# GPSIMD gather loop: semaphore pacing between groups of indirect row gathers in the attention phase

A Trainium2 kernel in raw Bass, reviewed for correctness before it was run.

## The reference

~~~python
import numpy as np
import jax
import jax.numpy as jnp
def _softmax(x, axis=-1):
    return jax.nn.softmax(x, axis=axis)
def _gelu(x):
    return jax.nn.gelu(x, approximate=True)
def _silu(x):
    return jax.nn.silu(x)
def _sigmoid(x):
    return jax.nn.sigmoid(x)
def _layernorm(x, axis=-1, eps=1e-05):
    m = jnp.mean(x, axis=axis, keepdims=True)
    v = jnp.var(x, axis=axis, keepdims=True)
    return (x - m) / jnp.sqrt(v + eps)
def _scatter_add(tgt, idx, src, axis=0):
    return tgt.at[idx].add(src)
def _segment_sum(src, seg, n):
    return jax.ops.segment_sum(src, seg, n)
kernel_name = 'mk_audio_tower_d1_tok_audfeat256_r4_81ca60'
def setup_inputs(seed: int=0):
    np.random.seed(seed)
    _w = jnp.asarray
    def _rec_inputs():
        import jax
        import jax.numpy as jnp
        _rk = jax.random.key(seed)
        x = 7.22013e-05 + 1.00017 * jax.random.normal(jax.random.fold_in(_rk, 1), (16, 750, 64), jnp.float32)
        return x
    x = _rec_inputs()
    def _L0_tok_setup():
        import jax, jax.numpy as jnp
        import numpy as np
        B, T, D = (8, 1024, 64)
        N_RECUR = 2
        TW = 15
        STRIDE = 2
        key = jax.random.key(seed)
        ks = jax.random.split(key, 8)
        glorot = (2.0 / (D + D)) ** 0.5
        X = jax.random.normal(ks[0], (B, T, D), dtype=jnp.float32)
        W_in = jax.random.normal(ks[1], (N_RECUR, D, D), dtype=jnp.float32) * glorot
        b_in = jax.random.normal(ks[2], (N_RECUR, D), dtype=jnp.float32) * 0.05
        W_out = jax.random.normal(ks[3], (N_RECUR, D, D), dtype=jnp.float32) * glorot
        b_out = jax.random.normal(ks[4], (N_RECUR, D), dtype=jnp.float32) * 0.05
        core_diag = jnp.ones((D,), dtype=jnp.float32)
        conv_filter = jax.random.normal(ks[5], (TW,), dtype=jnp.float32) * (2.0 / (TW + 1)) ** 0.5
        return {'X': X, 'W_in': W_in, 'b_in': b_in, 'W_out': W_out, 'b_out': b_out, 'core_diag': core_diag, 'conv_filter': conv_filter, 'stride': STRIDE}
    _L0_tok_all = _L0_tok_setup()
    _L0_tok_in = {k: v for k, v in _L0_tok_all.items() if k in ('W_in', 'b_in', 'W_out', 'b_out', 'core_diag', 'conv_filter')}
    del _L0_tok_all
    def _L0_attn_setup():
        import jax, jax.numpy as jnp
        import numpy as np
        B, S, D = (32, 512, 64)
        LN_EPS = 1e-05
        def layer_norm(x, g, b):
            mu = jnp.mean(x, axis=-1, keepdims=True)
            var = jnp.mean(jnp.square(x - mu), axis=-1, keepdims=True)
            return (x - mu) * jax.lax.rsqrt(var + LN_EPS) * g + b
        def gru_scan(x, w_ih, w_hh, b_ih, b_hh):
            H = w_hh.shape[1]
            xp = jnp.einsum('bsd,hd->bsh', x, w_ih) + b_ih
            xp = jnp.swapaxes(xp, 0, 1)
            h0 = jnp.zeros((x.shape[0], H), x.dtype)
            def step(h, xt):
                gh = h @ w_hh.T + b_hh
                r = jax.nn.sigmoid(xt[:, :H] + gh[:, :H])
                z = jax.nn.sigmoid(xt[:, H:2 * H] + gh[:, H:2 * H])
                n = jnp.tanh(xt[:, 2 * H:] + r * gh[:, 2 * H:])
                h_new = (1.0 - z) * n + z * h
                return (h_new, h_new)
            _, ys = jax.lax.scan(step, h0, xp)
            return jnp.swapaxes(ys, 0, 1)
        key = jax.random.key(seed)
        ks = jax.random.split(key, 16)
        s = 1.0 / np.sqrt(D)
        u = lambda k, shape: jax.random.uniform(k, shape, jnp.float32, -s, s)
        return {'x': jax.random.normal(ks[0], (B, S, D), jnp.float32), 'ln_g': jnp.ones((D,), jnp.float32), 'ln_b': jnp.zeros((D,), jnp.float32), 'fwd_w_ih': u(ks[1], (3 * D, D)), 'fwd_w_hh': u(ks[2], (3 * D, D)), 'fwd_b_ih': u(ks[3], (3 * D,)), 'fwd_b_hh': u(ks[4], (3 * D,)), 'rev_w_ih': u(ks[5], (3 * D, D)), 'rev_w_hh': u(ks[6], (3 * D, D)), 'rev_b_ih': u(ks[7], (3 * D,)), 'rev_b_hh': u(ks[8], (3 * D,)), 'gate_w': u(ks[9], (D, 2 * D)), 'gate_b': u(ks[10], (D,)), 'out_w': u(ks[11], (D, D)), 'out_b': u(ks[12], (D,))}
    _L0_attn_all = _L0_attn_setup()
    _L0_attn_in = {k: v for k, v in _L0_attn_all.items() if k in ('ln_g', 'ln_b', 'fwd_w_ih', 'fwd_w_hh', 'fwd_b_ih', 'fwd_b_hh', 'rev_w_ih', 'rev_w_hh', 'rev_b_ih', 'rev_b_hh', 'gate_w', 'gate_b', 'out_w', 'out_b')}
    del _L0_attn_all
    def _L0_ffn_setup():
        import jax, jax.numpy as jnp
        import numpy as np
        DIM = 64
        HEADS = 8
        NUM_KEYS = 64
        NUM_KV = NUM_KEYS ** 2
        PK_TOPK = 16
        FINAL_TOPK = 16
        DIM_KEY = DIM // 2
        P = 2
        def _pk(x, Wq_pk, pk_keys):
            b, n, _ = x.shape
            q = (x @ Wq_pk).reshape(b, n, P, HEADS, DIM_KEY).transpose(2, 0, 1, 3, 4)
            sim = jnp.einsum('pbnhd,pkhd->pbnhk', q, pk_keys)
            scores, idx = jax.lax.top_k(sim, PK_TOPK)
            idx0 = idx[0]
            idx1 = idx[1] * NUM_KEYS
            index = (idx0[..., :, None] + idx1[..., None, :]).reshape(b, n, HEADS, PK_TOPK * PK_TOPK)
            score = (scores[0][..., :, None] + scores[1][..., None, :]).reshape(b, n, HEADS, PK_TOPK * PK_TOPK)
            final_scores, pk_idx = jax.lax.top_k(score, FINAL_TOPK)
            final_indices = jnp.take_along_axis(index, pk_idx, axis=-1)
            final_scores = jax.nn.softmax(final_scores, axis=-1)
            return (final_scores, final_indices)
        key = jax.random.key(seed)
        ks = jax.random.split(key, 7)
        b, n = (2, 256)
        std = 0.02
        x = jax.random.normal(ks[0], (b, n, DIM), dtype=jnp.float32)
        Wq_pk = jax.random.normal(ks[1], (DIM, P * HEADS * DIM_KEY), dtype=jnp.float32) * std
        pk_keys = jax.random.normal(ks[2], (P, NUM_KEYS, HEADS, DIM_KEY), dtype=jnp.float32) * std
        Wq = jax.random.normal(ks[3], (DIM, HEADS * DIM), dtype=jnp.float32) * std
        keys_table = jax.random.normal(ks[4], (NUM_KV * HEADS, DIM), dtype=jnp.float32) * std
        values_table = jax.random.normal(ks[5], (NUM_KV * HEADS, DIM), dtype=jnp.float32) * std
        Wo = jax.random.normal(ks[6], (DIM * HEADS, DIM), dtype=jnp.float32) * std
        return {'x': x, 'Wq_pk': Wq_pk, 'pk_keys': pk_keys, 'Wq': Wq, 'keys_table': keys_table, 'values_table': values_table, 'Wo': Wo}
    _L0_ffn_all = _L0_ffn_setup()
    _L0_ffn_in = {k: v for k, v in _L0_ffn_all.items() if k in ('Wq_pk', 'pk_keys', 'Wq', 'keys_table', 'values_table', 'Wo')}
    del _L0_ffn_all
    return {'x': x, 'L0_tok_W_in': _L0_tok_in['W_in'], 'L0_tok_b_in': _L0_tok_in['b_in'], 'L0_tok_W_out': _L0_tok_in['W_out'], 'L0_tok_b_out': _L0_tok_in['b_out'], 'L0_tok_core_diag': _L0_tok_in['core_diag'], 'L0_tok_conv_filter': _L0_tok_in['conv_filter'], 'L0_attn_ln_g': _L0_attn_in['ln_g'], 'L0_attn_ln_b': _L0_attn_in['ln_b'], 'L0_attn_fwd_w_ih': _L0_attn_in['fwd_w_ih'], 'L0_attn_fwd_w_hh': _L0_attn_in['fwd_w_hh'], 'L0_attn_fwd_b_ih': _L0_attn_in['fwd_b_ih'], 'L0_attn_fwd_b_hh': _L0_attn_in['fwd_b_hh'], 'L0_attn_rev_w_ih': _L0_attn_in['rev_w_ih'], 'L0_attn_rev_w_hh': _L0_attn_in['rev_w_hh'], 'L0_attn_rev_b_ih': _L0_attn_in['rev_b_ih'], 'L0_attn_rev_b_hh': _L0_attn_in['rev_b_hh'], 'L0_attn_gate_w': _L0_attn_in['gate_w'], 'L0_attn_gate_b': _L0_attn_in['gate_b'], 'L0_attn_out_w': _L0_attn_in['out_w'], 'L0_attn_out_b': _L0_attn_in['out_b'], 'L0_ffn_Wq_pk': _L0_ffn_in['Wq_pk'], 'L0_ffn_pk_keys': _L0_ffn_in['pk_keys'], 'L0_ffn_Wq': _L0_ffn_in['Wq'], 'L0_ffn_keys_table': _L0_ffn_in['keys_table'], 'L0_ffn_values_table': _L0_ffn_in['values_table'], 'L0_ffn_Wo': _L0_ffn_in['Wo']}
def reference(x, L0_tok_W_in, L0_tok_b_in, L0_tok_W_out, L0_tok_b_out, L0_tok_core_diag, L0_tok_conv_filter, L0_attn_ln_g, L0_attn_ln_b, L0_attn_fwd_w_ih, L0_attn_fwd_w_hh, L0_attn_fwd_b_ih, L0_attn_fwd_b_hh, L0_attn_rev_w_ih, L0_attn_rev_w_hh, L0_attn_rev_b_ih, L0_attn_rev_b_hh, L0_attn_gate_w, L0_attn_gate_b, L0_attn_out_w, L0_attn_out_b, L0_ffn_Wq_pk, L0_ffn_pk_keys, L0_ffn_Wq, L0_ffn_keys_table, L0_ffn_values_table, L0_ffn_Wo):
    import jax
    import jax.numpy as jnp
    def _L0_tok_ref(X, W_in, b_in, W_out, b_out, core_diag, conv_filter, stride):
        import jax, jax.numpy as jnp
        import numpy as np
        B, T, D = (8, 1024, 64)
        N_RECUR = 2
        TW = 15
        STRIDE = 2
        out = X
        for i in range(W_in.shape[0]):
            out = jnp.tanh(out @ W_in[i] + b_in[i])
        out = jnp.abs(core_diag)[None, None, :] * out * out
        n = W_out.shape[0]
        for i in range(n):
            out = jnp.tanh(out @ W_out[n - 1 - i] + b_out[n - 1 - i])
        tw = conv_filter.shape[0]
        pad = tw // 2
        out = jnp.pad(out, ((0, 0), (pad, pad), (0, 0)))
        d = out.shape[-1]
        kernel = jnp.broadcast_to(conv_filter[:, None, None], (tw, 1, d))
        out_pool = jax.lax.conv_general_dilated(out, kernel, window_strides=(stride,), padding='VALID', dimension_numbers=('NWC', 'WIO', 'NWC'), feature_group_count=d)
        return out_pool
    def _L0_attn_ref(x, ln_g, ln_b, fwd_w_ih, fwd_w_hh, fwd_b_ih, fwd_b_hh, rev_w_ih, rev_w_hh, rev_b_ih, rev_b_hh, gate_w, gate_b, out_w, out_b):
        import jax, jax.numpy as jnp
        import numpy as np
        B, S, D = (32, 512, 64)
        LN_EPS = 1e-05
        def layer_norm(x, g, b):
            mu = jnp.mean(x, axis=-1, keepdims=True)
            var = jnp.mean(jnp.square(x - mu), axis=-1, keepdims=True)
            return (x - mu) * jax.lax.rsqrt(var + LN_EPS) * g + b
        def gru_scan(x, w_ih, w_hh, b_ih, b_hh):
            H = w_hh.shape[1]
            xp = jnp.einsum('bsd,hd->bsh', x, w_ih) + b_ih
            xp = jnp.swapaxes(xp, 0, 1)
            h0 = jnp.zeros((x.shape[0], H), x.dtype)
            def step(h, xt):
                gh = h @ w_hh.T + b_hh
                r = jax.nn.sigmoid(xt[:, :H] + gh[:, :H])
                z = jax.nn.sigmoid(xt[:, H:2 * H] + gh[:, H:2 * H])
                n = jnp.tanh(xt[:, 2 * H:] + r * gh[:, 2 * H:])
                h_new = (1.0 - z) * n + z * h
                return (h_new, h_new)
            _, ys = jax.lax.scan(step, h0, xp)
            return jnp.swapaxes(ys, 0, 1)
        residual = x
        xn = layer_norm(x, ln_g, ln_b)
        fwd_out = gru_scan(xn, fwd_w_ih, fwd_w_hh, fwd_b_ih, fwd_b_hh)
        rev_out = gru_scan(xn[:, ::-1], rev_w_ih, rev_w_hh, rev_b_ih, rev_b_hh)[:, ::-1]
        g = jax.nn.sigmoid(jnp.concatenate([fwd_out, rev_out], axis=-1) @ gate_w.T + gate_b)
        combined = g * fwd_out + (1.0 - g) * rev_out
        out = combined @ out_w.T + out_b
        return out + residual
    def _L0_ffn_ref(x, Wq_pk, pk_keys, Wq, keys_table, values_table, Wo):
        import jax, jax.numpy as jnp
        import numpy as np
        DIM = 64
        HEADS = 8
        NUM_KEYS = 64
        NUM_KV = NUM_KEYS ** 2
        PK_TOPK = 16
        FINAL_TOPK = 16
        DIM_KEY = DIM // 2
        P = 2
        def _pk(x, Wq_pk, pk_keys):
            b, n, _ = x.shape
            q = (x @ Wq_pk).reshape(b, n, P, HEADS, DIM_KEY).transpose(2, 0, 1, 3, 4)
            sim = jnp.einsum('pbnhd,pkhd->pbnhk', q, pk_keys)
            scores, idx = jax.lax.top_k(sim, PK_TOPK)
            idx0 = idx[0]
            idx1 = idx[1] * NUM_KEYS
            index = (idx0[..., :, None] + idx1[..., None, :]).reshape(b, n, HEADS, PK_TOPK * PK_TOPK)
            score = (scores[0][..., :, None] + scores[1][..., None, :]).reshape(b, n, HEADS, PK_TOPK * PK_TOPK)
            final_scores, pk_idx = jax.lax.top_k(score, FINAL_TOPK)
            final_indices = jnp.take_along_axis(index, pk_idx, axis=-1)
            final_scores = jax.nn.softmax(final_scores, axis=-1)
            return (final_scores, final_indices)
        b, n, d = x.shape
        q = (x @ Wq).reshape(b, n, HEADS, DIM) * DIM ** (-0.5)
        kv_scores, indices = _pk(x, Wq_pk, pk_keys)
        offsets = jnp.arange(HEADS, dtype=indices.dtype) * NUM_KV
        ind = indices + offsets[None, None, :, None]
        k = jnp.einsum('bnhk,bnhkd->bnhd', kv_scores, keys_table[ind])
        v = jnp.einsum('bnhk,bnhkd->bnhd', kv_scores, values_table[ind])
        sim = jnp.einsum('bihd,bjhd->bhij', q, k)
        neg = -jnp.finfo(sim.dtype).max
        causal = jnp.tril(jnp.ones((n, n), dtype=bool))
        sim = jnp.where(causal, sim, neg)
        attn = jax.nn.softmax(sim, axis=-1)
        out = jnp.einsum('bhij,bjhd->bhid', attn, v)
        out = out.transpose(0, 2, 1, 3).reshape(b, n, HEADS * DIM)
        return out @ Wo
    h = _L0_tok_ref(x, L0_tok_W_in, L0_tok_b_in, L0_tok_W_out, L0_tok_b_out, L0_tok_core_diag, L0_tok_conv_filter, 2)
    h = h + _L0_attn_ref(_layernorm(h, axis=-1), L0_attn_ln_g, L0_attn_ln_b, L0_attn_fwd_w_ih, L0_attn_fwd_w_hh, L0_attn_fwd_b_ih, L0_attn_fwd_b_hh, L0_attn_rev_w_ih, L0_attn_rev_w_hh, L0_attn_rev_b_ih, L0_attn_rev_b_hh, L0_attn_gate_w, L0_attn_gate_b, L0_attn_out_w, L0_attn_out_b)
    h = h + _L0_ffn_ref(_layernorm(h, axis=-1), L0_ffn_Wq_pk, L0_ffn_pk_keys, L0_ffn_Wq, L0_ffn_keys_table, L0_ffn_values_table, L0_ffn_Wo)
    return h
_drawn_inputs = setup_inputs
def setup_inputs(seed=0):
    import zlib
    import numpy as np
    out = dict(_drawn_inputs(seed))
    spreads = {'L0_tok_core_diag': (1.0, 0.2), 'L0_attn_ln_g': (1.0, 0.6), 'L0_attn_ln_b': (0.0, 0.558)}
    factors = {'L0_attn_fwd_w_hh': 2.907,
     'L0_attn_fwd_b_ih': 5.897,
     'L0_attn_fwd_b_hh': 8.0,
     'L0_attn_rev_w_hh': 3.361,
     'L0_attn_rev_b_ih': 4.79,
     'L0_attn_rev_b_hh': 8.0,
     'L0_attn_gate_b': 8.0,
     'L0_ffn_Wq_pk': 8.0,
     'L0_ffn_pk_keys': 8.0,
     'L0_ffn_Wq': 64.0,
     'L0_ffn_keys_table': 64.0,
     'L0_ffn_values_table': 8.0,
     'L0_ffn_Wo': 8.0}
    for name, (base, spread) in spreads.items():
        noise = np.random.default_rng([zlib.crc32(name.encode()), seed]).standard_normal(out[name].shape)
        drawn = base * np.exp(spread * noise) if base else spread * noise
        out[name] = jnp.asarray(drawn.astype(out[name].dtype))
    for name, factor in factors.items():
        out[name] = (out[name] * factor).astype(out[name].dtype)
    return out
~~~

## The kernel before

This version passed the check below.

Parts that the change does not touch are left out, as marked.

~~~python
from contextlib import ExitStack
import numpy as np
import concourse.bass as bass
from concourse import mybir
ALU = mybir.AluOpType
ACT = mybir.ActivationFunctionType
AX_X = mybir.AxisListType.X
F32 = mybir.dt.float32
U32 = mybir.dt.uint32
B, T_IN, D = 16, 750, 64
TAPS, STRIDE = 15, 2
T = (T_IN - 1) // STRIDE + 1
PAD = TAPS // 2
PAIRS = B // 2
H, K, NK = 8, 16, 64
TT = 125
NT = T // TT
BLK = T_IN // TT
EPS = 1e-5
LOWEST = -3.0e38
HIGHEST = 3.0e38
HK = H * K
SEGMENTS = []
# ... lines 24 to 29 left out
CAND = sum(na * nb for _, na, nb in SEGMENTS)
PAIR_ROWS = (TT + 1) // 2
GROUP = 7
NG = -(-PAIR_ROWS // GROUP)
GROUPS = [range(g * GROUP, min((g + 1) * GROUP, PAIR_ROWS)) for g in range(NG)]
GH = 4
DH = H - GH
CHUNKS = NK * NK // 128
HALF = CHUNKS // 2
STEPS = DH * HALF
PIECE = 8
SLOTS = 4
HEADS = NT * H
LEN = 15
FIELDS = [
# ... lines 45 to 48 left out
EARLY = [
# ... lines 50 to 53 left out
HALVES = [("pick", CHUNKS * 128), ("moves", 16 * 128), ("drop", 2 * 128), ("iota_keys", NK * K), ("ident", 128), ("rank", K)]
WIDTH = sum(w for _, w in FIELDS)
EARLY_WIDTH = sum(w for _, w in EARLY)
HALVES_WIDTH = sum(w for _, w in HALVES)
V_BTOK, V_CORE, V_LNG, V_LNB, V_FILT = 0, 4, 5, 6, 7
V_GATEB = V_FILT + TAPS
V_OUTB = V_GATEB + 1
V_EPS = V_OUTB + 1
# ... lines 62 to 67 left out
def build(nc, x, pack, early, halves, table, dense, minus, out):
    hu = nc.dram_tensor("rows_in", (2, B, D, T), F32).ap()
    with ExitStack() as ctx:
        cst = ctx.enter_context(nc.sbuf_tensor("cst", [128, WIDTH], F32))
        keymat = ctx.enter_context(nc.sbuf_tensor("keymat", [68, 1024], F32))
        ps = ctx.enter_context(nc.psum_tensor("ps", [128, 8, 512], F32))
        col = fields(cst, FIELDS)
        with ExitStack() as until_mix:
            hist = until_mix.enter_context(nc.sbuf_tensor("hist", [128, T, B], F32))
            resall = until_mix.enter_context(nc.sbuf_tensor("resall", [128, PAIRS, T], F32))
            with ExitStack() as until_gru:
                def sb(name, shape):
                    return until_gru.enter_context(nc.sbuf_tensor(name, shape, F32))
# ... lines 81 to 90 left out
def token_mixer(nc, x, packs, csts, col, core, steps, resall, ps):
    vec = col["vecs"]
    with ExitStack() as ctx:
        def sb(name, shape):
            return [ctx.enter_context(nc.sbuf_tensor(f"{name}{u}", shape, F32)) for u in range(2)]
        def sem(name):
            return [ctx.enter_context(nc.semaphore(f"a_{name}{u}")) for u in range(2)]
# ... lines 98 to 109 left out
        s_cst, s_setup = (ctx.enter_context(nc.semaphore(n)) for n in ("a_consts_loaded", "a_setup_done"))
# ... lines 111 to 273 left out
def gru(nc, col, steps, states, ps):
    N = 2 * B
    FIRST = 8
    chunks = T // LEN
    assert chunks * LEN == T and chunks % 2 == 1
    with ExitStack() as ctx:
        def sb(name, shape, dt=F32):
            return ctx.enter_context(nc.sbuf_tensor(name, shape, dt))
        def sem(name):
            return ctx.enter_context(nc.semaphore(name))
# ... lines 284 to 302 left out
        BIAS_LINKS = 11
# ... lines 304 to 410 left out
        @block.gpsimd
        def _(pool):
            nc.gpsimd.nop().then_inc(s_kept, 2)
            def step(s, q, j, more):
                k = (q * LEN + j) % 2
                pool.wait_ge(s_st, s + 2)
                pool.sem_inc(s_passed, 1)
                nc.gpsimd.tensor_copy(states[:, bass.ds(s, 1), :].rearrange("p o b -> p (o b)"), after[:, k, 1::2]).then_inc(s_kept, 1)
            run(pool, step)
def turn_and_fold(nc, col, states, hist, keymat, ps):
    with nc.semaphore("b_key_product") as s_mm, nc.semaphore("b_copied") as s_cp, nc.Block() as block:
# ... lines 422 to 437 left out
def mix(nc, col, hist, resall, hu, ps):
    vec = col["vecs"]
    with ExitStack() as ctx:
        def sb(name, shape):
            return ctx.enter_context(nc.sbuf_tensor(name, shape, F32))
        def sem(name):
            return ctx.enter_context(nc.semaphore(name))
# ... lines 445 to 450 left out
        sd = sb("sd", [128, 2, T])
        s_gp, s_g, s_dp, s_m1, s_m2 = (sem(n) for n in ("m_gate_product", "m_gate", "m_diff_product", "m_gated", "m_mixed"))
        s_op, s_h, s_mp, s_c, s_q = (sem(n) for n in ("m_out_product", "m_h", "m_mean", "m_centred", "m_squared"))
        s_vp, s_sd, s_r, s_u = (sem(n) for n in ("m_variance", "m_deviation", "m_inverted", "m_u"))
# ... lines 455 to 467 left out
        def _(pe):
# ... lines 469 to 471 left out
            for i in range(PAIRS + 3):
                if i < PAIRS:
                    if i >= 2:
                        pe.wait_ge(s_g, i - 1)
                    both(i % 2, "gate", i).then_inc(s_gp, 1)
                    if i >= 1:
# ... lines 478 to 499 left out
        def _(act):
            for i in range(PAIRS + 3):
                if i < PAIRS:
                    act.wait_ge(s_gp, i + 1)
                    nc.scalar.activation(gate[:, i, :], ps[:, i % 2, 0:T], ACT.Sigmoid,
                                         bias=vec[:, V_GATEB:V_GATEB + 1]).then_inc(s_g, 1)
                if 0 <= i - 2 < PAIRS:
                    p = i - 2
# ... lines 508 to 519 left out
        def _(dve):
            for i in range(PAIRS + 3):
                if i < PAIRS:
                    dve.wait_ge(s_g, i + 1)
                    dve.wait_ge(s_dp, i + 1)
                    nc.vector.tensor_tensor(mixed[:, i, :], gate[:, i, :], ps[:, 2, 0:T], ALU.mult).then_inc(s_m1, 1)
# ... lines 526 to 544 left out
SLICES = [
# ... lines 546 to 553 left out
SHARE = 3.55
ITEMS = [(h, c) for h in (7, 0, 1, 2, 3, 4, 5, 6) for c in range(NT)]
OLD = 5 * NT
SIM_AT = [2 + m * 7 // 3 for m in range(len(ITEMS))]
TURN_AT = [at + 4 for at in SIM_AT]
QUERY_AT = {4: 12, 6: 24, 0: 46, 2: 48}
VALUE_AT = {h: SIM_AT[3 * k] + 1 for k, h in enumerate((7, 0, 1, 2, 3, 4, 5, 6))}
EAT_AT = [u * 56 // (NT * NG) for u in range(NT * NG)]
AHEAD = 4
PART_AT = {1: 3, 2: 19, 3: 35, 0: 48}
# ... lines 564 to 612 left out
    units = [{key: at for at, key in sorted(bank[which].items(), reverse=True)} for which in range(2)]
    return dve, act, units
def present(key, kind):
    name, i = key
    front = name in ("score", "score2", "rank", "turn") or name == "part" and i < 2
    if kind == "prologue":
        return front
    if kind == "epilogue":
        return name in ("sim", "turn_probs") and i < OLD or name == "value" and i in (7, 0, 1, 2, 3)
    if front:
        return kind != "last"
    if kind == "first":
        return not (name in ("sim", "turn_probs") and i < OLD or name == "value" and i in (7, 0, 1, 2, 3))
    return True
def ordinals(units):
    tables = []
    for first in units:
        table = {}
        for kind in ("prologue", "first", "mid", "last", "epilogue"):
            keys = [key for key, at in sorted(first.items(), key=lambda x: x[1]) if present(key, kind)]
            table[kind] = {key: i + 1 for i, key in enumerate(keys)}
        tables.append(table)
    return tables
def attention(nc, cst, keymat, halves, table, dense, minus, hu, out, ps):
    ident = cst["ident"]
    dve_at, act_at, units = places()
    order = ordinals(units)
    size = [{kind: len(table[kind]) for kind in table} for table in order]
    assert max(dve_at.values()) < STEPS and max(max(first.values()) for first in units) < STEPS - 1
    assert all(units[1]["turn", c] >= max(at for first in units for (name, u), at in first.items() if name == "eat" and u // NG == c)
               for c in range(NT))
    query_order = {h: i for i, h in enumerate(sorted(range(0, H, 2), key=lambda h: units[0]["query", h]))}
    value_order = {h: i for i, h in enumerate(sorted(range(H), key=lambda h: units[0]["value", h]))}
    with ExitStack() as ctx:
        BF16 = mybir.dt.bfloat16
        def sb(name, shape, dt=F32):
            return ctx.enter_context(nc.sbuf_tensor(name, shape, dt))
        def sem(name):
            return ctx.enter_context(nc.semaphore(name))
        rows = sb("rows", [128, PAIR_ROWS, 2 * D])
        wmat = sb("wmat", [128, NT, PAIR_ROWS, 8])
        idxT = sb("idxT", [128, NT, PAIR_ROWS], U32)
        kvT = sb("kvT", [128, H, T])
        kvg = sb("kvg", [128, GH, T])
        vout = sb("vout", [TT, H, NT, D])
        kdup = sb("kdup", [68, DH, 2, NK])
        kpart = sb("kpart", [68, DH, 2, 4, NK // 2])
        parts = sb("parts", [128, 2, 2, T], BF16)
        left = sb("left", [128, 2, T])
        dtab = sb("dtab", [128, SLOTS, PIECE * 128])
        half = sb("half", [128, HALVES_WIDTH], BF16)
        ex = sb("ex", [128, 2, 2, T])
        w = sb("w", [128, 2, 2, T])
        u_front, u_dense = sb("u_front", [68, T]), sb("u_dense", [68, T])
        h_now = sb("h_now", [128, T])
        rank_front, rank_dense = sb("rank_front", [128, DH, T], BF16), sb("rank_dense", [128, DH, T], BF16)
        sc = sb("sc", [TT, 16, NK])
        top = sb("top", [TT, 16, K])
        topi = sb("topi", [TT, 16, K], U32)
        topf = sb("topf", [TT, 2, GH, K])
        topb = sb("topb", [TT, 2, DH, K], BF16)
        cs = sb("cs", [TT, H, CAND])
        ci = sb("ci", [TT, GH, CAND])
        fin = sb("fin", [TT, H, K])
        posi = sb("posi", [TT, GH, K], U32)
        posf = sb("posf", [TT, GH, K])
        hot = sb("hot", [TT, 2, K, CAND])
        idxf = sb("idxf", [TT, GH, K])
        idxd = sb("idxd", [TT, 2, GH, K])
        ew = sb("ew", [TT, H, K])
        ewd = sb("ewd", [TT, 2, GH, K])
        esum = sb("esum", [TT, H])
        einv = sb("einv", [TT, GH])
        lnz = sb("lnz", [TT, DH])
        mz = sb("mz", [TT, 68])
        sel = sb("sel", [TT, DH, CAND])
        more = sb("more", [TT, DH, 4])
        wgt = sb("wgt", [TT, DH, 2, K], BF16)
        eq = sb("eq", [TT, 2, NK, K], BF16)
        eq4 = sb("eq4", [TT, DH, 2, NK, 4], BF16)
        qt = sb("qt", [128, H, T])
        sm = sb("sm", [TT, 2, T])
        prob = sb("prob", [TT, 2, T])
        probT = sb("probT", [TT, 2, T])
        dg = sb("dg", [TT, 2, TT])
        mx = sb("mx", [TT, 3, len(ITEMS)])
        osb = sb("osb", [TT, NT, D])
        hv = fields(half, HALVES)
        pick = hv["pick"].rearrange("p (c k) -> p c k", c=CHUNKS)
        moves = hv["moves"].rearrange("p (r b k) -> p r b k", r=8, b=2)
        drop = hv["drop"].rearrange("p (b k) -> p b k", b=2)
        s_pt, s_hi, s_mid, s_lo = (sem(n) for n in ("d_part_product", "d_part_high", "d_part_middle", "d_part_low"))
        s_kdup, s_blank = sem("d_keys_placed"), sem("c_unused_rows_zeroed")
        s_half, s_passed = sem("c_halves_loaded"), sem("c_passed")
        s_row, s_h = sem("c_rows_loaded"), sem("c_residual_loaded")
        s_piece = [sem(f"c_piece_loaded{i}") for i in range(SLOTS)]
        s_cur = sem("c_row_promoted")
        s_X, s_D, s_ex, s_w, s_main, s_acc = (sem(n) for n in ("d_exponent", "d_rank_sum", "d_exp", "d_weight", "d_product", "d_head_copied"))
        s_empty = [sem("c_bank5_emptied"), sem("c_bank6_emptied")]
        s_fs, s_fs2, s_fk = sem("c_score_product"), sem("c_score_product2"), sem("c_scores_used")
        s_fd = sem("c_front_vector_chain")
        s_few, s_fexp, s_es, s_ln = sem("c_exponents_ready"), sem("c_exponentials"), sem("c_sums_ready"), sem("c_sums_logged")
        s_eq, s_rk = sem("c_rank_ones"), sem("c_rank_product")
        s_fi, s_ft, s_um, s_fT = sem("c_indices_and_weights"), sem("c_turned"), sem("c_max_rows_copied"), sem("c_turned_copied")
        s_g = [sem(f"c_gathered{g}") for g in range(NG)]
        s_rf, s_kg = sem("c_row_slots_used"), sem("c_kv_promoted")
        s_av, s_aq = sem("c_vout_product"), sem("c_q_product")
        s_s, s_e, s_ri, s_dg, s_tp = (sem(n) for n in ("c_sim", "c_exp", "c_sum_inverted", "c_scaled_identity", "c_probs_turned"))
        s_o, s_osb, s_out = sem("c_out_summed"), sem("c_out_copied"), sem("c_out_stored")
        block = ctx.enter_context(nc.Block())
        def run(eng, front, promote, begin, step):
            for p in range(STEPS):
                front(p, "prologue", 0, 0)
            begin(0, "prologue")
            def batch(n, kind):
                for p in range(STEPS):
                    step(p, kind, n)
                    if p == 1:
                        promote(n, "prologue" if kind == "first" else "mid")
                    if kind != "last":
                        front(p, kind, n + 1, n * NT + NT)
            batch(0, "first")
            with eng.Fori(0, B - 2) as i:
                batch(i + 1, "mid")
            batch(B - 1, "last")
            for p in range(TURN_AT[OLD] + 1):
                step(p, "epilogue", B)
        def nothing(*_):
            pass
        def is_first(f, upto):
            return isinstance(f, int) and f < upto
        def emptied(which, kind, n, key, before=0):
            sz = size[which]
            after_first = sz["prologue"] + sz["first"]
            rank = order[which][kind][key] - before
            if kind == "prologue":
                return rank
            if kind == "first":
                return sz["prologue"] + rank
            if kind == "epilogue":
                return after_first + (B - 2) * sz["mid"] + sz["last"] + rank
            return n * sz["mid"] + (after_first - sz["mid"] + rank)
        def items(at, p, kind):
            return [m for m in range(len(ITEMS)) if at[m] == p and present(("sim", m), kind)]
        def count(n, m):
            return n * len(ITEMS) + (m - OLD)
        def here(which, p, kind):
            return [key for key, at in units[which].items() if at == p and present(key, kind)]
        def settle(eng):
            eng.sem_inc(s_passed, 1)
        @block.sync
        def _(sp):
            def row(b):
                sp.dma_start(u_front[0:64, :], hu[1, bass.ds(b, 1)].rearrange("o d t -> (o d) t")).then_inc(s_row, 16)
            def piece(i):
                h, part = i // 4, slice((i % 4) * PIECE * 128, (i % 4 + 1) * PIECE * 128)
                sp.dma_start(dtab[:, i % SLOTS, :], dense[h, :, part]).then_inc(s_piece[i % SLOTS], 16)
            def store(n):
                sp.wait_ge(s_osb, n)
                dst = out[bass.ds(n - 1, 1)].rearrange("o (c t) d -> t (o c) d", c=NT)
                sp.dma_start(dst, osb[:]).then_inc(s_out, 16)
            def batch(n, kind):
                sp.wait_ge(s_cur, n + 1)
                sp.dma_start(h_now[0:64], hu[0, bass.ds(n, 1)].rearrange("o d t -> (o d) t")).then_inc(s_h, 16)
                if kind != "last":
                    sp.wait_ge(s_X, n * STEPS + AHEAD)
                    row(n + 1)
                for i in range(4 * DH):
                    if i == 11 and kind != "first":
                        store(n)
                    if not (kind == "last" and i + SLOTS >= 4 * DH):
                        sp.wait_ge(s_main, n * STEPS + 4 * (i + 1))
                        piece((i + SLOTS) % (4 * DH))
            sp.dma_start(kdup[64:68], minus.rearrange("r h (j k) -> r h j k", j=2)).then_inc(s_kdup, 16)
            row(0)
            for i in range(SLOTS):
                piece(i)
            batch(0, "first")
            with sp.Fori(0, B - 2) as i:
                batch(i + 1, "mid")
            batch(B - 1, "last")
            store(B)
            sp.wait_ge(s_out, 16 * (B + 1))
        @block.gpsimd
        def _(pool):
            for blank in (u_front[64:68], keymat[64:68], kpart[64:68], h_now[64:128], qt[64:128]):
                nc.gpsimd.memset(blank, 0.0).then_inc(s_blank, 1)
            pool.dma_start(half[:], halves[:]).then_inc(s_half, 16)
            with pool.Fori(0, B) as n:
                for c in range(NT):
                    pool.wait_ge(s_fT, n * NT + (c + 1))
                    for g in range(NG):
                        pool.wait_ge(s_rf, n * (NT * NG) + (c * NG + g + 1))
                        settle(pool)
                        for t in GROUPS[g]:
                            nc.gpsimd.indirect_dma_start(
                                out=rows[:, t, :], out_offset=None, in_=table[:, :],
                                in_offset=bass.IndirectOffsetOnAxis(ap=idxT[:, c, t:t + 1], axis=0),
                            ).then_inc(s_g[g], 16)
                        share = 16 * len(GROUPS[g])
                        pool.wait_ge(s_g[g], n * (NT * share) + (c + 1) * share)
        @block.tensor
        def _(pe):
            def mm(out_, lhsT, rhs, start=True, stop=True, open_bank=False):
                return nc.tensor.matmul(out_, lhsT, rhs, start=start, stop=stop, skip_group_check=open_bank)
            nc.tensor.nop().then_inc(s_rf, NG)
            pe.wait_ge(s_half, 16)
            pe.wait_ge(s_kdup, 16 + 4)
            pe.wait_ge(s_blank, 5)
            def free(which, kind, n, key):
                if not (kind == "prologue" and order[which][kind][key] == 1):
                    pe.wait_ge(s_empty[which], emptied(which, kind, n, key, before=1))
            def front(p, kind, b, f0):
                n = b - 1
                for which in range(2):
                    for key in here(which, p, kind):
                        name, c = key
                        f = f0 + c
                        if name == "score":
                            free(0, kind, n, key)
                            pe.wait_ge(s_row, b * 16 + 16)
                            mm(ps[0:TT, 5, :], u_front[:, c * TT:(c + 1) * TT], keymat[:, 0:512]).then_inc(s_fs, 1)
                        if name == "score2":
                            free(1, kind, n, key)
                            pe.wait_ge(s_row, b * 16 + 16)
                            mm(ps[0:TT, 6, :], u_front[:, c * TT:(c + 1) * TT], keymat[:, 512:1024]).then_inc(s_fs2, 1)
                        if name == "part" and c < 2:
                            part(c, kind, n)
                        if name == "rank":
                            free(1, kind, n, key)
                            pe.wait_ge(s_eq, f + 1)
                            for h in range(DH):
                                for a in range(4):
                                    last = mm(ps[:, 6, h * TT:(h + 1) * TT], eq4[:, h, :, :, a].rearrange("p s k -> p (s k)"),
                                              hv["ident"][0:TT, 0:TT], start=(a == 0), stop=(a == 3))
                            last.then_inc(s_rk, 1)
                        if name == "turn":
                            free(1, kind, n, key)
                            pe.wait_ge(s_fi, f + 1)
                            nc.tensor.transpose(ps[0:68, 6, 0:TT], mz[:], ident[0:TT, 0:TT])
                            nc.tensor.transpose(ps[:, 6, 128:128 + TT], idxd[:].rearrange("p s h k -> p (s h k)"), ident[0:TT, 0:TT])
                            nc.tensor.transpose(ps[:, 6, 256:256 + TT], ewd[:].rearrange("p s h k -> p (s h k)"),
                                                ident[0:TT, 0:TT]).then_inc(s_ft, 1)
            def exponent(n, p):
                h, half, r = p // HALF, p % HALF // 8, p % 8
                if r == 0:
                    pe.wait_ge(s_lo, n * (2 * DH) + (2 * h + half + 1))
                if p == AHEAD:
                    pe.wait_ge(s_cur, n + 1)
                if not (isinstance(n, int) and n == 0 and p == 0):
                    pe.wait_ge(s_ex, n * STEPS + p)
                u = u_front if p < AHEAD else u_dense
                for j in range(2):
                    if r == 0 and half == 1:
                        mm(ps[:, j, 0:T], drop[:, j, :], parts[:, h % 2, 0, :], start=False, stop=True, open_bank=True)
                    if r == 0 and half == 0:
                        mm(ps[:, j, 0:T], kdup[:, h].rearrange("p j k -> p (j k)"), u[:, :], start=True, stop=True, open_bank=True)
                    last = mm(ps[:, j, 0:T], moves[:, r, j, :], parts[:, h % 2, half, :], start=False, stop=True, open_bank=True)
                last.then_inc(s_X, 1)
            def part(i, kind, n):
                h, half = i // 2, i % 2
                free(half, kind, n, ("part", i))
                if h == 0:
                    pe.wait_ge(s_row, n * 16 + 32)
                    pe.wait_ge(s_um, n * NT + NT + 2)
                else:
                    pe.wait_ge(s_cur, n + 1)
                u = u_front if h == 0 else u_dense
                mm(ps[:, 5 + half, 0:T], kpart[:, h, half].rearrange("p a k -> p (a k)"), u[:, :]).then_inc(s_pt, 1)
            def ranks(n, p):
                if not (isinstance(n, int) and n == 0 and p == 0):
                    pe.wait_ge(s_w, n * STEPS + p)
                rank = rank_front if p < AHEAD else rank_dense
                for j in range(2):
                    last = mm(ps[:, 2 + j, 0:T], pick[:, (p % HALF) * 2 + j, :], rank[:, p // HALF, :])
                last.then_inc(s_D, 1)
            def product(n, p):
                if p % 4 == 0:
                    pe.wait_ge(s_piece[p // 4 % SLOTS], n * (16 * DH) + 16 * (p // 4 // SLOTS + 1))
                pe.wait_ge(s_w, n * STEPS + (p + 1))
                if p % HALF == 0:
                    pe.wait_ge(s_acc, n * DH + (p // HALF + 1))
                for j in range(2):
                    at = (p % 4) * 2 + j
                    last = mm(ps[:, 4, 0:T], dtab[:, (p // 4) % SLOTS, at * 128:(at + 1) * 128], w[:, p % 2, j, :],
                              start=(p % HALF == 0 and j == 0), stop=(p % HALF == HALF - 1 and j == 1))
                last.then_inc(s_main, 1)
            def gathered(u, kind, n):
                c, g = u // NG, u % NG
                which = 0 if ("eat", u) in units[0] else 1
                free(which, kind, n, ("eat", u))
                if g == 0:
                    pe.wait_ge(s_fT, n * NT + (c + 1))
                share = 16 * len(GROUPS[g])
                pe.wait_ge(s_g[g], n * (NT * share) + (c + 1) * share)
                for i, t in enumerate(GROUPS[g]):
                    last = mm(ps[:, 5 + which, i * 8:(i + 1) * 8], rows[:, t, :], wmat[:, c, t, :])
                last.then_inc(s_rf, 1)
            def kv_ready(h, n):
                if h == H - 1:
                    pe.wait_ge(s_acc, n * DH + 1)
                elif h >= GH:
                    pe.wait_ge(s_acc, n * DH + (h - GH + 2))
                else:
                    pe.wait_ge(s_kg, n)
            def query(h, kind, n):
                free(0, kind, n, ("query", h))
                settle(pe)
                mm(ps[:, 5, 0:T], cst["wq"][0:68, h * D:(h + 2) * D], u_dense[:, :]).then_inc(s_aq, 1)
            def value(h, kind, n):
                free(0, kind, n, ("value", h))
                kv_ready(h, n)
                for c in range(NT):
                    last = mm(ps[0:TT, 5, c * D:(c + 1) * D], kvT[:, h, c * TT:(c + 1) * TT],
                              cst["wo"][:, h * D:(h + 1) * D])
                last.then_inc(s_av, 1)
            def sim(m, kind, n):
                h, c = ITEMS[m]
                free(0, kind, n, ("sim", m))
                kv_ready(h, n)
                mm(ps[0:TT, 5, 0:(c + 1) * TT], qt[:, h, c * TT:(c + 1) * TT], kvT[:, h, 0:(c + 1) * TT]).then_inc(s_s, 1)
            def turn_probs(m, kind, n):
                h, c = ITEMS[m]
                free(1, kind, n, ("turn_probs", m))
                pe.wait_ge(s_dg, count(n, m) + 1)
                for j in range(c + 1):
                    last = mm(ps[0:TT, 6, j * TT:(j + 1) * TT], prob[:, m % 2, j * TT:(j + 1) * TT], dg[:, m % 2, :])
                last.then_inc(s_tp, 1)
            def weigh(m, kind, n):
                h, c = ITEMS[m]
                pe.wait_ge(s_empty[1], emptied(1, kind, n, ("turn_probs", m)))
                if c == 0:
                    pe.wait_ge(s_empty[0], emptied(0, kind, n, ("value", h)))
                if m == OLD:
                    pe.wait_ge(s_h, n * 16 + 16)
                    if kind != "first":
                        pe.wait_ge(s_osb, n)
                    mm(ps[0:TT, 7, 0:NT * D], cst["causal"][:, 0:TT], cst["wq"][:, 0:NT * D], start=True, stop=False)
                    for j in range(NT):
                        mm(ps[0:TT, 7, j * D:(j + 1) * D], h_now[:, j * TT:(j + 1) * TT], ident[:, 0:D], start=False, stop=False)
                for j in range(c + 1):
                    last = mm(ps[0:TT, 7, c * D:(c + 1) * D], probT[:, m % 2, j * TT:(j + 1) * TT], vout[:, h, j, :],
                              start=False, stop=(m == OLD - 1 and j == c))
                if m == OLD - 1:
                    last.then_inc(s_o, 1)
            def ready(b, kind):
                pe.wait_ge(s_row, b * 16 + 16)
                pe.wait_ge(s_um, b * NT + NT)
                pe.wait_ge(s_empty[1], emptied(1, kind, b - 1, ("rank", NT - 1)))
            def begin(b, kind):
                ready(b, kind)
                exponent(b, 0)
                ranks(b, 0)
            def step(p, kind, n):
                following = (n, p + 1) if p + 1 < STEPS else (n + 1, 0)
                dense = kind != "epilogue" and not (kind == "last" and p + 1 == STEPS)
                if dense:
                    if p + 1 == STEPS:
                        ready(n + 1, kind)
                    exponent(*following)
                if p >= 1 and kind != "epilogue":
                    product(n, p - 1)
                if p == 0 and kind != "first":
                    product(n - 1, STEPS - 1)
                if dense:
                    ranks(*following)
                for name, i in here(0, p, kind) + here(1, p, kind):
                    if name == "sim":
                        sim(i, kind, n)
                    if name == "query":
                        query(i, kind, n)
                    if name == "value":
                        value(i, kind, n)
                    if name == "turn_probs":
                        turn_probs(i, kind, n)
                    if name == "part" and i >= 2:
                        part(i, kind, n)
                    if name == "eat":
                        gathered(i, kind, n)
                for m in items(TURN_AT, p - 1, kind):
                    weigh(m, kind, n)
            run(pe, front, nothing, begin, step)
        @block.scalar
        def _(act):
            def part_high(i, n):
                h, half = i // 2, i % 2
                at = 2 * DH if h == 0 else 0
                act.wait_ge(s_pt, n * (2 * DH) + (at + i + 1))
                before = n * STEPS + ((HALF * (h - 2) + STEPS * (h == 0)) + 8 * half + 9 - half)
                if not (isinstance(before, int) and before <= 0):
                    act.wait_ge(s_X, before)
                nc.scalar.copy(parts[:, h % 2, half, :], ps[:, 5 + half, 0:T]).then_inc(s_hi, 1)
            def part_middle(i, kind, n):
                h, half = i // 2, i % 2
                act.wait_ge(s_empty[half], emptied(half, kind, n, ("part", i)))
                nc.scalar.copy(parts[64:128, h % 2, half, :], left[64:128, half, :]).then_inc(s_mid, 1)
            def front(p, kind, b, f0):
                n = b - 1
                for key in here(0, p - 1, kind) + here(1, p - 1, kind):
                    if key[0] == "part" and key[1] < 2:
                        part_high(key[1], n)
# ... lines 1014 to 1076 left out
            def softmax(m, kind, n):
                J = (ITEMS[m][1] + 1) * TT
# ... lines 1079 to 1086 left out
            def turn_probs(m, n):
                J = (ITEMS[m][1] + 1) * TT
# ... lines 1089 to 1125 left out
        def _(dve):
# ... lines 1127 to 1138 left out
            LINKS = 42
# ... lines 1140 to 1357 left out
            def mask(m, kind, n):
                c = ITEMS[m][1]
                J = (c + 1) * TT
# ... lines 1361 to 1383 left out
def kernel(**inputs):
# ... lines 1385 to 1393 left out
    args = [nc.dram_tensor(name, a.shape, mybir.dt.from_np(a.dtype), kind="ExternalInput").ap()
            for name, a in arrays.items()]
    result = nc.dram_tensor("out_dram", (B, T, D), F32, kind="ExternalOutput").ap()
# ... lines 1397 to 1399 left out
def pack_constants(inputs):
# ... lines 1401 to 1441 left out
    f["lastbias"] = low(np.tile(w["tok_b_out"][0], 6)[None])
# ... lines 1443 to 1497 left out
~~~

## The change

The GPSIMD stream gathers key/value rows with indirect DMAs, seven per group, nine groups per chunk and three chunks per batch entry. The change lets GPSIMD start on the next group while the tail of the current one is still landing, so the DMA queue does not run empty between groups. The consumer on TensorE still waits for the whole group before it multiplies the rows.

~~~diff
--- before.py
+++ after.py
@@ -809,9 +809,9 @@
                                 out=rows[:, t, :], out_offset=None, in_=table[:, :],
                                 in_offset=bass.IndirectOffsetOnAxis(ap=idxT[:, c, t:t + 1], axis=0),
                             ).then_inc(s_g[g], 16)
                         share = 16 * len(GROUPS[g])
-                        pool.wait_ge(s_g[g], n * (NT * share) + (c + 1) * share)
+                        pool.wait_ge(s_g[g], n * (NT * share) + (c * share + share - 16))
         @block.tensor
         def _(pe):
             def mm(out_, lhsT, rhs, start=True, stop=True, open_bank=False):
                 return nc.tensor.matmul(out_, lhsT, rhs, start=start, stop=stop, skip_group_check=open_bank)
~~~

## The check

The check is the build for the chip, then a run in the instruction-level simulator with its race detector on. The run must end, and the outputs must be finite and agree with the reference within bounds. The ways it can end:

A. it passes
B. a data race: two accesses to the same memory (SBUF, PSUM or DRAM) that nothing orders, a PSUM bank conflict among them
C. a semaphore race: a wait that different increments can meet, or an increment or clear that is not ordered with a wait and can change what the wait sees
D. deadlock or hang: instructions wait on each other for ever, whether the build finds the cycle, the simulator stops, or the run times out
E. NaN or inf turns up in an output or on the way
F. wrong values: finite, but they differ from the reference by more than the check allows
G. a read of memory that was never written or still holds another tile's data, or an access out of bounds
H. the build refuses the kernel: no space, an operand or instruction that the hardware rules do not allow, or a check of the builder such as low-precision accumulation
I. the chip stops the program with an error

## The review, before the run

Sizes first. T = 375, NT = 3, PAIR_ROWS = 63, GROUP = 7 and NG = 9, so every group has seven gathers and `share` is 112. Each `s_g[g]` gains 112 per chunk and 336 per batch entry. GPSIMD used to stop at `n*336 + (c+1)*112`. It now stops at `n*336 + c*112 + 96`, one DMA's increment short.

**Rows, read after write.** `gathered` on TensorE still has `pe.wait_ge(s_g[g], n * (NT * share) + (c + 1) * share)`. That is the full count, so all seven gathers have landed before any `mm(... rows[:, t, :], wmat[:, c, t, :])`. Safe.

**Rows, reused for the next chunk.** GPSIMD waits for `s_rf >= n*27 + c*9 + g + 1`. With the initial `then_inc(s_rf, NG)`, that count is reached when TensorE has eaten the same group of the previous chunk. TensorE had first waited for that group's full `s_g[g]`. The chain from old DMA to TensorE to `s_rf` to new DMA orders both the overwrite of unread rows and the write after write. It does not need the changed line. Safe.

**idxT.** A gather still in flight reads `idxT[:, c, t:t+1]`. The next batch entry's index copy follows TensorE's `turn`. The assert on `units[1]["turn", c]` places that turn at or after every `eat` of the same chunk, and each eat waited for the full `s_g`. Safe.

**Carry-over between trips.** Before any new gather increments `s_g[g]`, the `s_rf` wait has shown that the earlier 112 all arrived. The base `n*336 + c*112` is therefore settled, and only the seven current gathers are open. No count is unreachable, because 96 < 112, so there is no new deadlock. The end of the block is covered by TensorE's full waits.

**Queue depth.** About one extra gather can overlap the next group's seven. Nothing shown gives a limit that eight would exceed.

**The changed wait itself.** Seven indirect DMAs are issued back to back, all with `.then_inc(s_g[g], 16)` and no wait between them. Together they can add 112, and the new wait is met at 96. The Trainium skill's DMA page says each DMA's sixteen engines post their increments independently. It adds that two DMAs in flight on one semaphore can fill each other's count, and that DMAs on one queue are not ordered in completion.

So 96 can be the first six gathers complete. It can also be gathers two to seven, or thirteen or fourteen engine increments from each of the seven. The wait names no particular set of DMAs, and the remaining 16 increments are concurrent with it. The old value had only one possible meaning: every increment issued so far on that semaphore.

This holds in every group from the first trip (n = 0, c = 0, g = 0, wait 96). No data depends on the wait, so values should stay right. A detector that checks semaphore use can still object to the wait itself, whether or not a later memory access relies on it.

The surrounding code points the same way. `s_piece` has one semaphore per slot and `s_g` one per group, so waits elsewhere ask for a total with nothing else outstanding. What could let this version pass is a simulator that treats completions on one GPSIMD queue as ordered.

**Shapes, dtypes, numerics, PSUM.** None are touched. TensorE's bank use still follows `s_empty` and `free`.

The place that deserves the least trust is `pool.wait_ge(s_g[g], n * (NT * share) + (c * share + share - 16))`.

A 0.25, B 0.05, C 0.62, D 0.03, E 0.01, F 0.01, G 0.01, H 0.01, I 0.01

Forecast: C

## The result

The version failed with a semaphore race.

~~~text
SemaphoreRace: Pool (I-2873) waits for semaphore $215 c_gathered0 >= 96, which can be met by Pool (I-2848) (incremented it to 16), Pool (I-2851) (incremented it to 32), Pool (I-2854) (incremented it to 48), Pool (I-2857) (incremented it to 64), Pool (I-2860) (incremented it to 80), Pool (I-2863) (incremented it to 96) and also by Pool (I-2851) (incremented it to 32), Pool (I-2854) (incremented it to 48), Pool (I-2857) (incremented it to 64), Pool (I-2860) (incremented it to 80), Pool (I-2863) (incremented it to 96), Pool (I-2866) (incremented it to 112): on hardware the wait may pass after either.
~~~

## The repair

A later version passed the same check. Against the failing version:

~~~diff
--- before.py
+++ after.py
@@ -709,18 +709,19 @@
         s_cur = sem("c_row_promoted")
         s_X, s_D, s_ex, s_w, s_main, s_acc = (sem(n) for n in ("d_exponent", "d_rank_sum", "d_exp", "d_weight", "d_product", "d_head_copied"))
         s_empty = [sem("c_bank5_emptied"), sem("c_bank6_emptied")]
         s_fs, s_fs2, s_fk = sem("c_score_product"), sem("c_score_product2"), sem("c_scores_used")
         s_fd = sem("c_front_vector_chain")
         s_few, s_fexp, s_es, s_ln = sem("c_exponents_ready"), sem("c_exponentials"), sem("c_sums_ready"), sem("c_sums_logged")
         s_eq, s_rk = sem("c_rank_ones"), sem("c_rank_product")
         s_fi, s_ft, s_um, s_fT = sem("c_indices_and_weights"), sem("c_turned"), sem("c_max_rows_copied"), sem("c_turned_copied")
         s_g = [sem(f"c_gathered{g}") for g in range(NG)]
+        s_gl = [sem(f"c_gathered_last{g}") for g in range(NG)]
         s_rf, s_kg = sem("c_row_slots_used"), sem("c_kv_promoted")
         s_av, s_aq = sem("c_vout_product"), sem("c_q_product")
         s_s, s_e, s_ri, s_dg, s_tp = (sem(n) for n in ("c_sim", "c_exp", "c_sum_inverted", "c_scaled_identity", "c_probs_turned"))
         s_o, s_osb, s_out = sem("c_out_summed"), sem("c_out_copied"), sem("c_out_stored")
         block = ctx.enter_context(nc.Block())
         def run(eng, front, promote, begin, step):
             for p in range(STEPS):
                 front(p, "prologue", 0, 0)
             begin(0, "prologue")
@@ -798,25 +799,25 @@
             for blank in (u_front[64:68], keymat[64:68], kpart[64:68], h_now[64:128], qt[64:128]):
                 nc.gpsimd.memset(blank, 0.0).then_inc(s_blank, 1)
             pool.dma_start(half[:], halves[:]).then_inc(s_half, 16)
             with pool.Fori(0, B) as n:
                 for c in range(NT):
                     pool.wait_ge(s_fT, n * NT + (c + 1))
                     for g in range(NG):
                         pool.wait_ge(s_rf, n * (NT * NG) + (c * NG + g + 1))
                         settle(pool)
-                        for t in GROUPS[g]:
+                        share = 16 * (len(GROUPS[g]) - 1)
+                        for i, t in enumerate(GROUPS[g]):
                             nc.gpsimd.indirect_dma_start(
                                 out=rows[:, t, :], out_offset=None, in_=table[:, :],
                                 in_offset=bass.IndirectOffsetOnAxis(ap=idxT[:, c, t:t + 1], axis=0),
-                            ).then_inc(s_g[g], 16)
-                        share = 16 * len(GROUPS[g])
-                        pool.wait_ge(s_g[g], n * (NT * share) + (c * share + share - 16))
+                            ).then_inc(s_gl[g] if i == len(GROUPS[g]) - 1 else s_g[g], 16)
+                        pool.wait_ge(s_g[g], n * (NT * share) + (c + 1) * share)
         @block.tensor
         def _(pe):
             def mm(out_, lhsT, rhs, start=True, stop=True, open_bank=False):
                 return nc.tensor.matmul(out_, lhsT, rhs, start=start, stop=stop, skip_group_check=open_bank)
             nc.tensor.nop().then_inc(s_rf, NG)
             pe.wait_ge(s_half, 16)
             pe.wait_ge(s_kdup, 16 + 4)
             pe.wait_ge(s_blank, 5)
             def free(which, kind, n, key):
@@ -897,20 +898,21 @@
                     last = mm(ps[:, 4, 0:T], dtab[:, (p // 4) % SLOTS, at * 128:(at + 1) * 128], w[:, p % 2, j, :],
                               start=(p % HALF == 0 and j == 0), stop=(p % HALF == HALF - 1 and j == 1))
                 last.then_inc(s_main, 1)
             def gathered(u, kind, n):
                 c, g = u // NG, u % NG
                 which = 0 if ("eat", u) in units[0] else 1
                 free(which, kind, n, ("eat", u))
                 if g == 0:
                     pe.wait_ge(s_fT, n * NT + (c + 1))
-                share = 16 * len(GROUPS[g])
+                share = 16 * (len(GROUPS[g]) - 1)
                 pe.wait_ge(s_g[g], n * (NT * share) + (c + 1) * share)
+                pe.wait_ge(s_gl[g], n * (NT * 16) + (c + 1) * 16)
                 for i, t in enumerate(GROUPS[g]):
                     last = mm(ps[:, 5 + which, i * 8:(i + 1) * 8], rows[:, t, :], wmat[:, c, t, :])
                 last.then_inc(s_rf, 1)
             def kv_ready(h, n):
                 if h == H - 1:
                     pe.wait_ge(s_acc, n * DH + 1)
                 elif h >= GH:
                     pe.wait_ge(s_acc, n * DH + (h - GH + 2))
                 else:
~~~

## Which parts matter

Each of these was run through the same check:

- only the part of the repair at lines 718 to 718 (from `s_rf, s_kg = sem("c_row_slots_used"), sem("c_kv_promoted")`) of the failing version: failed with a semaphore race, as before
- only the part of the repair at lines 807 to 807 (from `for t in GROUPS[g]:`) of the failing version: failed with a semaphore race, as before
- the repair without its part at lines 811 to 813 (from `).then_inc(s_g[g], 16)`) of the failing version: failed with a semaphore race, as before
- the repair without its part at lines 906 to 908 (from `share = 16 * len(GROUPS[g])`) of the failing version: deadlocked ("DeadlockException: Deadlock detected! / simulate(): machine quiescent with 39 timeline(s) still parked — deadlock: /   core 0 I-10715: parked on SemWait { wait: SyncWait { sync_type: semaphore, id: 194, ant_name: Some("d_rank_sum"), wait_mode: sem_ge_imm, wait_value: Some(3), wait_reg: None }, receive_overhead_ns: 11 }")

## Why

The fault is GPSIMD's wait after each group of gathers: `pool.wait_ge(s_g[g], n * (NT * share) + (c * share + share - 16))`. `PAIR_ROWS` is 63 and `GROUP` is 7, so each of the nine groups holds seven gathers and `share` is 112. The seven are issued without a wait between them, and each carries `.then_inc(s_g[g], 16)`.

The target 96 on `c_gathered0` means n = 0, c = 0, g = 0, since any later trip of that group adds at least 112. The message lists seven incrementers, I-2848 to I-2866 in steps of three. The first six bring the count to 96. The last six, I-2851 to I-2866, supply 96 as well. The wait does not say which six gathers are done, and the tool rejects it for that. The message does not rest on a conflicting memory access.

The old target, `(c + 1) * share`, needed all 112, so only one set of increments met it.

The repair gives the last gather of each group its own semaphore: `.then_inc(s_gl[g] if i == len(GROUPS[g]) - 1 else s_g[g], 16)`. Now `s_g[g]` gains 96 per chunk and GPSIMD waits for all 96, so only the first six gathers can meet it. The seventh may still be in flight, which keeps the overlap the change aimed at. TensorE waits for both semaphores before it reads `rows`. The next gather on `s_gl[g]` comes only after `s_rf` shows that TensorE consumed the previous one. This is a cure: the count now names definite DMAs.

The runs of parts agree:

- Line 718 alone only creates semaphores, and the race stays.
- Line 807 alone changes the loop header and sets a `share` that the old line overwrites before the wait. The race stays.
- Without lines 811 to 813, all seven gathers still increment `s_g[g]` and the failing version's wait stands, so the race stays. In that variant `s_gl` is never incremented. TensorE's wait on it could not be met, but the race was reported first.
- Without lines 906 to 908, the run deadlocks. In code order, GPSIMD issues the nine groups of chunk 0 and then waits in chunk 1 for `s_rf` >= 10. TensorE gives the tenth count at the end of its first `gathered`. Before that it waits for `s_g[0]` >= 112, which has only 96. The 16 missing can come only from chunk 1. TensorE waits for GPSIMD, and GPSIMD for TensorE.

The printed waiter of that deadlock, `d_rank_sum` at 3, looks like a downstream victim. `ranks` gives the count 1 in `begin` and 2 in step 0. If the first "eat" stands in step 0, as `EAT_AT` suggests, TensorE stops there. The body of `places` is left out, so this is only consistent.

So lines 811 to 813 remove the race, and lines 718, 807 and 906 to 908 are needed to support them. The smallest repair is to restore the old wait; that is the version before the change, which passed. It gives up the overlap.

The evidence does not show whether the overlap saves time, nor which wait the three partial runs that raced named, since their messages are not printed.

## On a chip

On a chip the wait could pass on different mixes of completions, because the Trainium skill's DMA page says that DMAs in flight on one semaphore can fill each other's count. In the code shown no data depends on it: TensorE waits for the full 112 before reading `rows`, and `s_rf` guards reuse. Wrong values are therefore unlikely and only the pacing would be loose; this rests on the code and that page, and no chip run is shown.

## The review in hindsight

The forecast was C and it was right. The deciding step was to ask which increments can make 96 when seven gathers of 16 are open: "So 96 can be the first six gathers complete. It can also be gathers two to seven". Those are the two sets in the tool's message. The review also kept the data hazards apart from the wait, through TensorE's full wait and the `s_rf` chain, and so did not slide into B.

One step is loose. Under queue depth it says "About one extra gather can overlap the next group's seven" and works with eight. Its own later remark allows thirteen or fourteen engine increments from each of the seven, in which case all seven may be unfinished when the wait passes. The bound is 16 missing increments in each group, not one missing gather, and the waits of the later groups of the chunk are on other semaphores. This follows from all seven using the same `s_g[g]`, together with the per-engine increments that the review cites. It did not affect the outcome.

It left open that the simulator might treat completions on one GPSIMD queue as ordered. The message rules that out for these gathers.

## What to carry to other kernels

When a wait on a DMA semaphore is lowered below the total of the increments outstanding on it, list which subsets of the open DMAs, partly finished ones included, reach the new value. If more than one does, the wait is a semaphore race, even when no data depends on it and all the DMAs come from one queue. To let the last transfer run on, give it a semaphore of its own and wait for the full total on the other. Then change every consumer's count to match and make each consumer of the last transfer's data wait on its semaphore too. A consumer left on the old total can deadlock, as it did here, and one that skips the new semaphore may read data that has not landed.
